# A change to a kernel

A Trainium2 kernel in raw Bass. Each change is traced through the code before it is run; then its result is given, and at the end why.

## The inputs

From the reference program:

~~~python
kernel_name = 'mk_decoder_preln_d1_seqx_r4_2e1123'
~~~

The reference program's inputs, by name, type and shape:

~~~text
x: float32 [32, 112, 256]
ctx_1024: float32 [32, 375, 256]
mask_BxSxS2_ik1: int32 [32, 112, 375]
L0_attn_norm1_w: float32 [256]
L0_attn_Wq: float32 [256, 256]
L0_attn_Wk: float32 [256, 256]
L0_attn_Wv: float32 [256, 256]
L0_attn_beta_w: float32 [256, 1]
L0_attn_beta_b: float32 [1]
L0_attn_Wo: float32 [256, 256]
L0_attn_alpha_logit: float32 [256]
L0_attn_norm2_w: float32 [256]
L0_attn_w_gate: float32 [256, 512]
L0_attn_w_up: float32 [256, 512]
L0_attn_w_down: float32 [512, 256]
L0_xattn_wq: float32 [256, 256]
L0_xattn_wk: float32 [256, 256]
L0_xattn_wv: float32 [256, 256]
L0_xattn_w_out: float32 [256, 256]
L0_ffn_gate_w: float32 [6, 256]
L0_ffn_gate_b: float32 [6]
L0_ffn_ew1: float32 [6, 256, 256]
L0_ffn_ew2: float32 [6, 256, 256]
L0_ffn_ew3: float32 [6, 256, 256]
L0_ffn_fc1: float32 [256, 256]
L0_ffn_fc2: float32 [256, 256]
L0_ffn_fc3: float32 [256, 256]
~~~

## The kernel

This version passes the check below. Parts that the changes do not touch are left out, as marked.

~~~python
from contextlib import ExitStack
import numpy as np
import concourse.bass as bass
from concourse import mybir
ALU = mybir.AluOpType
ACT = mybir.ActivationFunctionType
F32 = mybir.dt.float32
F32R = mybir.dt.float32r
BF16 = mybir.dt.bfloat16
I32 = mybir.dt.int32
AX = mybir.AxisListType.X
P = 128
B, T, D = 32, 112, 256
S2 = 375
HEADS, HD = 16, 16
FF = 512
NE, EW = 6, 256
GB = 4
G = B // GB
GT = GB * T
DC = D // P
FC = FF // P
KC = 3
KP = S2 // KC
S2E = S2 + 1
LEVELS = (2, 4, 8, 16, 32, 64)
BIG = float(2 ** 40)
ROWS = 3 * HD
HPB = 4
LN_EPS, RMS_EPS = 1e-5, 1e-6
M_SLNEG, M_SUNEG, M_LE, M_B1, M_BT = 0, 1, 2, 3, 4
N_MASKS = 5 + len(LEVELS)
def shape_constants():
    t = np.arange(T)
    row, col = t[:, None], t[None, :]
# ... lines 36 to 47 left out
def decoder_layer(nc, io, out):
    with ExitStack() as ctx:
        def sb_in(scope):
            return lambda name, shape, dt=F32: scope.enter_context(nc.sbuf_tensor(name, shape, dt))
        def sem(name):
            return ctx.enter_context(nc.semaphore(name))
        sb = sb_in(ctx)
        psum = ctx.enter_context(nc.psum_tensor("psum", [P, 8, 512], F32))
        bank = [psum[:, i, :] for i in range(8)]
# ... lines 57 to 62 left out
        half = sb("neg_half", [T, 2, GB])
        xwq = sb("xwq_sb", [P, DC, D])
        xwk = sb("xwk_sb", [P, DC, D])
        xwv = sb("xwv_sb", [P, DC, D])
        xwo = sb("xwo_sb", [P, DC, D])
        router = sb("router_sb", [P, DC, NE])
        e1 = sb("e1_sb", [P, NE + 1, DC, EW])
        e3 = sb("e3_sb", [P, NE + 1, DC, EW])
        e2 = sb("e2_sb", [P, NE + 1, DC, D])
        stats = sb("stats", [T, GB, 6])
        mv = sb("mv", [T, GB, 2])
        rs = sb("rs", [T, 2, GB])
        small = sb("small", [T, 6, GB])
        with ExitStack() as scope:
            w1 = sb_in(scope)
# ... lines 78 to 132 left out
            rden = w2("rden", [T, HEADS, 1])
            on = w2("on", [T, HEADS, HD])
            onT = w2("onT", [P, DC, T])
        with ExitStack() as scope:
            w3 = sb_in(scope)
            h3 = w3("h3", [T, GB, D])
            h3T = w3("h3T", [P, DC, GT])
            logit = w3("logit", [T, GB, NE])
            prob = w3("prob", [T, GB, NE])
            cmp1 = w3("cmp1", [T, GB, NE, NE])
            rank = w3("rank", [T, GB, NE])
            wsum = w3("wsum", [T, GB, 1])
            gate = w3("gate", [T, GB, NE])
            sg3 = w3("sg3", [P, 2, GT])
            hid3 = w3("hid3", [P, 2, DC, GT])
        apart = {nc.gpsimd.engine: sem("pool_waited"), nc.vector.engine: sem("dve_waited")}
        names = """x_in w_in1 w_in2 w_in3 c_in setup_pool setup_dve setup_act alpha_t alpha_d
            stat1 var1 rs1 xn1 h1 ht_ps1 ht_act1 ht_dve1 q_ps k_ps v_ps q_sb va_sb v_scan tanh_b ksq kscale_a kscale_b kscale_c kscale
            kt_sb kT_ps vt_ps kT_sb vt_sb gram_ps aq_ps negs cmask tri0a tri0 aT_sb
            xps xsb tps_t tps_tt tri_up triT_up y_ps y_sb oT_ps oT_a oT_d wo_ps x1_sb x1_sq rms_a rms x_plus h2_sb h2t_ps h2t_a h2t_d
            g_ps u_ps silu hid_sb down_ps x_mlp""".split()
        s = {n: sem(n) for n in names}
        s2 = {n: sem("c_" + n) for n in """ctx0 ctx1 ready bn flags stat rs h hT_ps hT_sb q_ps q_hi q_lo k_ps k_hi k_lo v_ps v_sb qst0 qst1 kst0 kst1
            max_ps smax mt_ps negm negm_in sc_ps exp pv_done pv_ps pv_sb ot_ps rden on onT_ps onT_sb wo_ps x_new""".split()}
        s3 = {n: sem("e_" + n) for n in """stat rs h ht_ps ht_a ht_d lg_ps logit ex den prob cmp rank sel wsum gate g_ps u_ps silu hid d_ps x_new x_out""".split()}
        block = ctx.enter_context(nc.Block())
        def cols(j, width=T):
            return slice(j * width, (j + 1) * width)
        def head(stack, hd):
            return stack[:, hd % (HEADS // DC), hd // (HEADS // DC)]
        def over_rows(mask):
            return masks[:, mask, :].unsqueeze(1).broadcast_to([T, GB, T])
        def wait_apart(eng, semaphore, value):
            eng.wait_ge(semaphore, value)
            eng.sem_inc(apart[eng.engine], 1)
        def loaded(pair):
            return pair * 48 + 48
        def stacked(pair):
            return pair * 48 + 48
        @block.sync
        def _(sp):
            for g in range(G):
                sp.dma_start(x[:, g * GB:(g + 1) * GB, :], io["x"][g * GB:(g + 1) * GB].rearrange("b t d -> t b d")).then_inc(s["x_in"], 16)
            for tile, name in ((wq, "L0_attn_Wq"), (wk, "L0_attn_Wk"), (wv, "L0_attn_Wv"), (wo, "L0_attn_Wo"),
                               (wgate, "L0_attn_w_gate"), (wup, "L0_attn_w_up"), (wdown, "L0_attn_w_down")):
                sp.dma_start(tile[:], io[name].rearrange("(c p) n -> p c n", p=P)).then_inc(s["w_in1"], 16)
            sp.dma_start(wbeta[:], io["L0_attn_beta_w"]).then_inc(s["w_in1"], 16)
            for tile, name in ((xwq, "xwq"), (xwk, "xwk"), (xwv, "xwv"), (xwo, "xwo")):
                sp.dma_start(tile[:], io[name].rearrange("(c p) n -> p c n", p=P)).then_inc(s["w_in2"], 16)
            for tile, name in ((e1, "e1"), (e3, "e3"), (e2, "e2")):
                for e in range(NE + 1):
                    sp.dma_start(tile[:, e], io[name][e].rearrange("(c p) n -> p c n", p=P)).then_inc(s["w_in3"], 16)
            sp.dma_start(router[:], io["router"].rearrange("(c p) n -> p c n", p=P)).then_inc(s["w_in3"], 16)
            sp.wait_ge(s["x_mlp"], G)
            def load_context(pair, par):
                b = pair * 2 + par
                ready = s2["ctx0"] if par == 0 else s2["ctx1"]
                sp.dma_start(ctxT[:, par], io["ctxT"][bass.ds(b, 1)].rearrange("a (c p) k -> p (a c) k", p=P)).then_inc(ready, 16)
                sp.dma_start(maskq[:, par, :], io["mask"][bass.ds(b, 1)].rearrange("a q k -> (a q) k")).then_inc(ready, 16)
                sp.dma_start(maskk[:, par], io["maskT"][bass.ds(b, 1)].rearrange("a (c p) q -> p (a c) q", p=KP)).then_inc(ready, 16)
            def spread_heads(pair, par):
                b = pair * 2 + par
                for tile, src, r, ready, done in ((kst, khi, 0, "k_hi", "kst"), (kst, khi, 2, "k_hi", "kst"), (kst, klo, 1, "k_lo", "kst"),
                                                  (qst, qhi, 0, "q_hi", "qst"), (qst, qhi, 1, "q_hi", "qst"), (qst, qlo, 2, "q_lo", "qst")):
                    sp.wait_ge(s2[ready], b + 1)
                    dst = tile[par][r * HD:(r + 1) * HD]
                    sp.dma_start(dst.bitcast(F32), src[:].bitcast(F32)).then_inc(s2[f"{done}{par}"], 16)
            def spread_max(pair, par):
                b = pair * 2 + par
                sp.wait_ge(s2["negm"], b + 1)
                sp.dma_start(qst[par][ROWS:ROWS + 1].bitcast(F32), negm[:].bitcast(F32)).then_inc(s2["negm_in"], 16)
            load_context(0, 0)
            load_context(0, 1)
            sp.wait_ge(s2["ready"], 1)
            spread_heads(0, 0)
            def load_ahead(pair, par):
                b = pair * 2 + par
                sp.wait_ge(s2["v_ps"], b + 2)
                sp.wait_ge(s2["flags"], b + 2)
                load_context(pair + 1 + par, 1 - par)
            sp.wait_ge(s2["v_ps"], 1)
            sp.wait_ge(s2["flags"], 1)
            load_context(1, 0)
            spread_heads(0, 1)
# ... lines 217 to 223 left out
            load_ahead(last - 1, 0)
            spread_max(last - 1, 1)
            spread_heads(last, 0)
            spread_max(last, 0)
            spread_heads(last, 1)
            spread_max(last, 1)
            with sp.Fori(0, G) as g:
                sp.wait_ge(s3["x_new"], (g + 1) * (NE + 1))
                sp.dma_start(out[bass.ds(g * GB, GB)].rearrange("b t d -> t b d"), x[:, bass.ds(g * GB, GB), :]).then_inc(s3["x_out"], 16)
            sp.wait_ge(s3["x_out"], 16 * G)
        @block.gpsimd
        def _(pool):
            pool.dma_start(ident[:], io["ident"]).then_inc(s["c_in"], 16)
            pool.dma_start(masks[:], io["masks"]).then_inc(s["c_in"], 16)
            pool.dma_start(keep[:], io["keep"]).then_inc(s["c_in"], 16)
            for n, name in enumerate(("L0_attn_norm1_w", "L0_attn_norm2_w", "L0_attn_alpha_logit")):
                pool.dma_start(pcol[:, n, :], io[name]).then_inc(s["c_in"], 16)
            pool.dma_start(betab[:, 0:1], io["L0_attn_beta_b"].partition_broadcast(T)).then_inc(s["c_in"], 16)
            pool.dma_start(gateb[:], io["L0_ffn_gate_b"].partition_broadcast(T)).then_inc(s["c_in"], 16)
            nc.gpsimd.memset(half[:, 0, :], -0.5)
            nc.gpsimd.memset(half[:, 1, :], 0.5).then_inc(s["setup_pool"], 1)
            pool.wait_ge(s["setup_pool"], 1)
            with pool.Fori(0, G) as g:
                pool.wait_ge(s["var1"], g + 1)
                nc.gpsimd.tensor_tensor(rs[:], rs[:], half[:, 0:1, :].broadcast_to([T, 2, GB]), op=ALU.pow).then_inc(s["rs1"], 1)
                wait_apart(pool, s["tanh_b"], g + 1)
                nc.gpsimd.tensor_scalar(small[:, 0], small[:, 0], 0.5, 0.5, ALU.mult, ALU.add).then_inc(s["kscale_a"], 1)
                pool.wait_ge(s["kscale_a"], g + 1)
                nc.gpsimd.tensor_tensor(small[:, 1], small[:, 0], half[:, 1, :], op=ALU.pow)
                wait_apart(pool, s["ksq"], g + 1)
                nc.gpsimd.tensor_scalar(small[:, 2], small[:, 2], 1e-24, None, ALU.max).then_inc(s["kscale_b"], 1)
                pool.wait_ge(s["kscale_b"], g + 1)
                nc.gpsimd.tensor_tensor(small[:, 3], small[:, 2], half[:, 0, :], op=ALU.pow).then_inc(s["kscale_c"], 1)
                pool.wait_ge(s["kscale_c"], g + 1)
                nc.gpsimd.tensor_tensor(small[:, 4], small[:, 3], small[:, 1], op=ALU.mult).then_inc(s["kscale"], 1)
                pool.wait_ge(s["negs"], g + 1)
                for n in range(len(LEVELS)):
                    nc.gpsimd.tensor_tensor(cT[:, n], negT[:], over_rows(M_BT + 1 + n), op=ALU.mult).then_inc(s["cmask"], 1)
# ... lines 262 to 270 left out
            for part in (khi, klo):
                nc.gpsimd.memset(part[:, :, S2:S2E].bitcast(F32), 0.0)
            nc.gpsimd.tensor_scalar(negbig[:], ident[0:KP, 0:KP], -BIG, None, ALU.mult).then_inc(s2["ready"], 1)
            def mask_bias(pair, par):
                b = pair * 2 + par
                ready = s2["ctx0"] if par == 0 else s2["ctx1"]
                wait_apart(pool, ready, loaded(pair))
                nc.gpsimd.tensor_scalar(biasq[:, par, :], maskq[:, par, :], 1.0, -BIG, ALU.is_equal, ALU.mult)
                nc.gpsimd.tensor_scalar(flagk[:, par], maskk[:, par], 1.0, None, ALU.is_equal).then_inc(s2["flags"], 1)
            def rsqrt(b):
                pool.wait_ge(s2["stat"], b + 1)
                nc.gpsimd.tensor_tensor(rs[:, 0, 0:1], rs[:, 0, 0:1], half[:, 0, 0:1], op=ALU.pow).then_inc(s2["rs"], 1)
            for par in range(2):
                mask_bias(0, par)
                rsqrt(par)
            def two_ahead(pair, par):
                b = pair * 2 + par
                rsqrt(b + 2)
                pool.wait_ge(s2["sc_ps"], 6 * (b + 1))
                mask_bias(pair + 1, par)
            with pool.Fori(0, B // 2 - 2) as pair:
                for par in range(2):
                    two_ahead(pair, par)
            for par in range(2):
                two_ahead(B // 2 - 2, par)
            with pool.Fori(0, G) as g:
                pool.wait_ge(s3["stat"], g + 1)
                nc.gpsimd.tensor_tensor(rs[:, 0, :], rs[:, 0, :], half[:, 0, :], op=ALU.pow).then_inc(s3["rs"], 1)
        @block.tensor
        def _(pe):
            def transpose_in(src, b0, b1, done, last=True):
                for c in range(DC):
                    for j in range(GB):
                        mm = pe.transpose(bank[b0 if c == 0 else b1][:, cols(j)], src[:, j, cols(c, P)], ident[0:T, 0:T])
                mm.then_inc(done, 1)
            pe.wait_ge(s["c_in"], 16 * 8)
            pe.wait_ge(s["setup_dve"], 1)
            with pe.Fori(0, G) as g:
                pe.wait_ge(s["h1"], g + 1)
# ... lines 310 to 414 left out
            def transpose_h(pair, par):
                b = pair * 2 + par
                pe.wait_ge(s2["h"], b + 1)
                for c in range(DC):
                    mm = pe.transpose(bank[6][:, cols(c)], h2[:, cols(c, P)], ident[0:T, 0:T])
                mm.then_inc(s2["hT_ps"], 1)
            def project_q(pair, par):
                b = pair * 2 + par
                pe.wait_ge(s2["hT_sb"], b + 1)
                for m in range(DC):
                    for c in range(DC):
                        mm = pe.matmul(bank[6][:, (DC + m) * T:(DC + m + 1) * T], xwq[:, c, cols(m, P)], h2T[:, c], start=c == 0, stop=c == DC - 1)
                mm.then_inc(s2["q_ps"], 1)
# ... lines 428 to 444 left out
            def transpose_max(pair, par):
                b = pair * 2 + par
                pe.wait_ge(s2["smax"], HEADS * (b + 1))
                pe.transpose(bank[7][0:HEADS, 0:T], smax[:].rearrange("q h m -> q (h m)"), ident[0:T, 0:T]).then_inc(s2["mt_ps"], 1)
# ... lines 449 to 484 left out
            def transpose_on(pair, par):
                b = pair * 2 + par
                pe.wait_ge(s2["on"], b + 1)
                for c in range(DC):
                    mm = pe.transpose(bank[7][:, cols(c)], on[:].rearrange("q h d -> q (h d)")[:, cols(c, P)], ident[0:T, 0:T])
                mm.then_inc(s2["onT_ps"], 1)
            def project_out(pair, par):
                b = pair * 2 + par
                pe.wait_ge(s2["onT_sb"], b + 1)
                for c in range(DC):
                    mm = pe.matmul(bank[7][0:T, 0:D], onT[:, c], xwo[:, c], start=c == 0, stop=c == DC - 1)
                mm.then_inc(s2["wo_ps"], 1)
            def step(pair, par, ahead):
                b = pair * 2 + par
                nxt = (pair + par, 1 - par)
                scores(pair, par, 0)
                for n in range(1, 6):
                    scores(pair, par, n)
                    if n >= 2 and ahead >= 1:
                        row_max(*nxt, range(4 * (n - 2), 4 * (n - 2) + 2))
                    weighted_values(pair, par, n - 1)
                    if n >= 2 and ahead >= 1:
                        row_max(*nxt, range(4 * (n - 2) + 2, 4 * (n - 2) + 4))
                weighted_values(pair, par, 5)
                if ahead >= 2:
                    pe.wait_ge(s2["smax"], HEADS * (b + 2))
                    project_k(pair + 1, par, 0)
                if ahead >= 1:
                    if not (isinstance(b, int) and b == 0):
                        pe.wait_ge(s2["x_new"], b)
                    transpose_max(*nxt)
                if ahead >= 2:
                    project_k(pair + 1, par, 1)
                transpose_o(pair, par)
                if ahead >= 2:
                    transpose_h(pair + 1, par)
                    project_q(pair + 1, par)
                transpose_on(pair, par)
                if ahead >= 2:
                    project_v(pair + 1, par)
                project_out(pair, par)
# ... lines 526 to 538 left out
            step(0, 1, 2)
            with pe.Fori(1, B // 2 - 1) as pair:
                for par in range(2):
                    step(pair, par, 2)
            step(B // 2 - 1, 0, 1)
            step(B // 2 - 1, 1, 0)
            pe.wait_ge(s["w_in3"], 16 * (3 * (NE + 1) + 1))
            with pe.Fori(0, G) as g:
                pe.wait_ge(s3["h"], g + 1)
                transpose_in(h3, 0, 1, s3["ht_ps"])
                pe.wait_ge(s3["ht_a"], g + 1)
                pe.wait_ge(s3["ht_d"], g + 1)
                for j in range(GB):
                    for c in range(DC):
                        mm = pe.matmul(bank[2][0:T, cols(j, NE)], h3T[:, c, cols(j)], router[:, c], start=c == 0, stop=c == DC - 1)
                mm.then_inc(s3["lg_ps"], 1)
                def expand(e):
                    for m in range(DC):
                        it = DC * e + m
                        if it >= 2:
                            pe.wait_ge(s3["silu"], DC * (NE + 1) * g + it - 1)
                        for c in range(DC):
                            mm = pe.matmul(bank[4 + it % 2][:, 0:GT], e1[:, e, c, cols(m, P)], h3T[:, c], start=c == 0, stop=c == DC - 1)
                        mm.then_inc(s3["g_ps"], 1)
                        if it >= 2:
                            pe.wait_ge(s3["hid"], DC * (NE + 1) * g + it - 1)
                        for c in range(DC):
                            mm = pe.matmul(bank[6 + it % 2][:, 0:GT], e3[:, e, c, cols(m, P)], h3T[:, c], start=c == 0, stop=c == DC - 1)
                        mm.then_inc(s3["u_ps"], 1)
                def contract(e):
                    pe.wait_ge(s3["hid"], DC * (NE + 1) * g + DC * (e + 1))
                    if e == 0:
                        pe.wait_ge(s3["logit"], g + 1)
                    if e >= 2:
                        pe.wait_ge(s3["x_new"], (NE + 1) * g + e - 1)
                    for j in range(GB):
                        for c in range(DC):
                            mm = pe.matmul(bank[2 * (e % 2) + j // 2][0:T, cols(j % 2, D)], hid3[:, e % 2, c, cols(j)], e2[:, e, c], start=c == 0, stop=c == DC - 1)
                    mm.then_inc(s3["d_ps"], 1)
                expand(0)
                for e in range(1, NE + 1):
                    expand(e)
                    contract(e - 1)
                contract(NE)
        @block.scalar
        def _(act):
            act.wait_ge(s["c_in"], 16 * 8)
            nc.scalar.activation(pcol[:, 3, :], pcol[:, 2, :], ACT.Tanh, scale=0.5).then_inc(s["alpha_t"], 1)
            nc.scalar.mul(betab[:, 1:2], betab[:, 0:1], 0.5).then_inc(s["setup_act"], 1)
            act.wait_ge(s["setup_act"], 1)
            act.wait_ge(s["alpha_d"], 2)
            with act.Fori(0, G) as g:
                act.wait_ge(s["ht_ps1"], g + 1)
                nc.scalar.copy(hT[:, 0], bank[0][:, 0:GT]).then_inc(s["ht_act1"], 1)
                act.wait_ge(s["q_ps"], g + 1)
                for m in range(DC):
# ... lines 595 to 658 left out
            def negate_max(pair, par):
                b = pair * 2 + par
                act.wait_ge(s2["mt_ps"], b + 1)
                nc.scalar.mul(negm[:], bank[7][0:HEADS, 0:T], -1.0).then_inc(s2["negm"], 1)
            def step(pair, par, ahead):
                b = pair * 2 + par
                for n in range(6):
                    act.wait_ge(s2["sc_ps"], 6 * b + n + 1)
                    act.wait_ge(s2["pv_done"], 6 * b + n + 1)
                    nc.scalar.activation(pr[n % 2][:].rearrange("k (u i) q -> k u (i q)", u=2), psum[0:KP, 2 * (n % 2):2 * (n % 2) + 2, 0:GT], ACT.Exp,
                                         scale=1.0 / HD ** 0.5).then_inc(s2["exp"], 1)
                act.wait_ge(s2["pv_done"], 6 * b + 8)
                nc.scalar.copy(pv[:], bank[6][:, 0:GT]).then_inc(s2["pv_sb"], 1)
                if ahead >= 1:
                    negate_max(pair + par, 1 - par)
                if ahead >= 2:
                    split_projections(pair + 1, par, "k")
                act.wait_ge(s2["onT_ps"], b + 1)
                nc.scalar.copy(onT[:], bank[7][:, 0:2 * T]).then_inc(s2["onT_sb"], 1)
                if ahead >= 2:
                    split_projections(pair + 1, par, "v")
# ... lines 680 to 685 left out
            negate_max(0, 0)
            with act.Fori(0, B // 2 - 1) as pair:
                for par in range(2):
                    step(pair, par, 2)
            step(B // 2 - 1, 0, 1)
            step(B // 2 - 1, 1, 0)
            with act.Fori(0, G) as g:
                act.wait_ge(s3["ht_ps"], g + 1)
                nc.scalar.copy(h3T[:, 0], bank[0][:, 0:GT]).then_inc(s3["ht_a"], 1)
                act.wait_ge(s3["logit"], g + 1)
                nc.scalar.activation(prob[:], logit[:], ACT.Exp, scale=-1.0).then_inc(s3["ex"], 1)
                for it in range(DC * (NE + 1)):
                    act.wait_ge(s3["g_ps"], DC * (NE + 1) * g + it + 1)
                    if it >= 2:
                        act.wait_ge(s3["hid"], DC * (NE + 1) * g + it - 1)
                    nc.scalar.activation(sg3[:, it % 2], bank[4 + it % 2][:, 0:GT], ACT.Silu).then_inc(s3["silu"], 1)
        @block.vector
        def _(dve):
            dve.wait_ge(s["c_in"], 16 * 8)
            dve.wait_ge(s["w_in1"], 16 * 8)
            for c in range(DC):
                for w in (wq[:, c], wk[:, c], wv[:, c], wbeta[:, c:c + 1]):
                    nc.vector.tensor_scalar(w, w, pcol[:, 0, c:c + 1], None, ALU.mult)
                for w in (wgate[:, c], wup[:, c]):
                    last = nc.vector.tensor_scalar(w, w, pcol[:, 1, c:c + 1], None, ALU.mult)
            last.then_inc(s["setup_dve"], 1)
            dve.wait_ge(s["alpha_t"], 1)
            nc.vector.tensor_scalar(alpha[:, 0], pcol[:, 3], 0.5, 0.5, ALU.mult, ALU.add)
            nc.vector.tensor_scalar(alpha[:, 1], pcol[:, 3], -0.5, 0.5, ALU.mult, ALU.add).then_inc(s["alpha_d"], 1)
            dve.wait_ge(s["alpha_d"], 1)
            for c in range(DC):
                last = nc.vector.tensor_scalar(decay[:, c], keep[:], alpha[:, 1, c:c + 1], None, ALU.mult)
            last.then_inc(s["alpha_d"], 1)
            dve.wait_ge(s["alpha_d"], 2)
            dve.wait_ge(s["x_in"], 16 * G)
            def group_stats(g, done):
                for j in range(GB):
                    nc.vector.bn_stats(out=stats[:, j], in_=x[:, bass.ds(g * GB + j, 1), :].rearrange("t a d -> t (a d)")).then_inc(done, 1)
                wait_apart(dve, done, (GB + 1) * g + GB)
                for j in range(GB):
                    last = nc.vector.bn_aggr(out=mv[:, j], in_=stats[:, j])
                last.then_inc(done, 1)
                dve.wait_ge(done, (GB + 1) * (g + 1))
            with dve.Fori(0, G) as g:
                group_stats(g, s["stat1"])
# ... lines 731 to 761 left out
                NL = len(LEVELS)
# ... lines 763 to 800 left out
            def x_row(b):
                return x[:, bass.ds(b, 1), :].rearrange("t a d -> t (a d)")
# ... lines 803 to 807 left out
                nc.vector.tensor_scalar(rs[:, 0, 0:1], mv[:, 0, 1:2], LN_EPS, None, ALU.add).then_inc(s2["stat"], 1)
# ... lines 809 to 812 left out
            def low_k(pair, par):
                b = pair * 2 + par
                dve.wait_ge(s2["k_hi"], b + 1)
                for m in range(DC):
                    last = nc.vector.tensor_tensor(klo[:, m, 0:S2], bank[4 + m][:, 0:S2], khi[:, m, 0:S2].bitcast(F32), op=ALU.subtract)
                last.then_inc(s2["k_lo"], 1)
            def low_q(pair, par):
                b = pair * 2 + par
                dve.wait_ge(s2["q_hi"], b + 1)
                nc.vector.tensor_tensor(qlo[:], bank[6][:, 2 * T:4 * T].rearrange("p (m q) -> p m q", m=DC), qhi[:].bitcast(F32), op=ALU.subtract).then_inc(s2["q_lo"], 1)
# ... lines 823 to 831 left out
            def normalise_heads(b):
                dve.wait_ge(s2["ot_ps"], b + 1)
                o = bank[7][0:T, :].rearrange("q (h d) -> q h d", h=HEADS)
                nc.vector.reciprocal(rden[:], o[:, :, HD:HD + 1]).then_inc(s2["rden"], 1)
                dve.wait_ge(s2["rden"], b + 1)
                nc.vector.tensor_tensor(on[:], o[:, :, 0:HD], rden[:].broadcast_to([T, HEADS, HD]), op=ALU.mult).then_inc(s2["on"], 1)
            def add_row(b):
                dve.wait_ge(s2["wo_ps"], b + 1)
                nc.vector.tensor_tensor(x_row(b), x_row(b), bank[7][0:T, 0:D], op=ALU.add).then_inc(s2["x_new"], 1)
            def step(pair, par, ahead):
                b = pair * 2 + par
                if ahead >= 2:
                    normalise(b + 2)
                if ahead >= 1:
                    maxima(pair + par, 1 - par)
                normalise_heads(b)
                if ahead >= 2:
                    low_k(pair + 1, par)
                    low_q(pair + 1, par)
                add_row(b)
# ... lines 852 to 855 left out
            maxima(0, 0)
            with dve.Fori(0, B // 2 - 1) as pair:
                for par in range(2):
                    step(pair, par, 2)
            step(B // 2 - 1, 0, 1)
            step(B // 2 - 1, 1, 0)
            dve.wait_ge(s2["x_new"], B)
            with dve.Fori(0, G) as g:
                for j in range(GB):
                    nc.vector.bn_stats(out=stats[:, j], in_=x[:, bass.ds(g * GB + j, 1), :].rearrange("t a d -> t (a d)"))
                nc.vector.memset(junk[:, 0, 0:1], 0.0).then_inc(s3["den"], 1)
                wait_apart(dve, s3["den"], 3 * g + 1)
                for j in range(GB):
                    last = nc.vector.bn_aggr(out=mv[:, j], in_=stats[:, j])
                last.then_inc(s3["den"], 1)
                dve.wait_ge(s3["den"], 3 * g + 2)
                nc.vector.tensor_scalar(rs[:, 0, :], mv[:, :, 1], LN_EPS, None, ALU.add).then_inc(s3["stat"], 1)
                dve.wait_ge(s3["rs"], g + 1)
                for j in range(GB):
                    row = x[:, bass.ds(g * GB + j, 1), :].rearrange("t a d -> t (a d)")
                    last = nc.vector.tensor_scalar(h3[:, j], row, mv[:, j, 0:1], rs[:, 0, j:j + 1], ALU.subtract, ALU.mult)
                last.then_inc(s3["h"], 1)
                dve.wait_ge(s3["ht_ps"], g + 1)
                nc.vector.tensor_copy(h3T[:, 1], bank[1][:, 0:GT]).then_inc(s3["ht_d"], 1)
                dve.wait_ge(s3["lg_ps"], g + 1)
                nc.vector.tensor_tensor(logit[:], bank[2][0:T, 0:GB * NE].rearrange("t (j e) -> t j e", j=GB), gateb[:].unsqueeze(1).broadcast_to([T, GB, NE]), op=ALU.add).then_inc(s3["logit"], 1)
                dve.wait_ge(s3["ex"], g + 1)
                nc.vector.tensor_scalar(prob[:], prob[:], 1.0, None, ALU.add).then_inc(s3["prob"], 1)
                dve.wait_ge(s3["prob"], 2 * g + 1)
                nc.vector.reciprocal(prob[:], prob[:]).then_inc(s3["prob"], 1)
                dve.wait_ge(s3["prob"], 2 * g + 2)
                for e in range(NE):
                    mine = prob[:, :, e:e + 1]
                    if e > 0:
                        nc.vector.tensor_tensor(cmp1[:, :, e, 0:e], prob[:, :, 0:e], mine.broadcast_to([T, GB, e]), op=ALU.is_ge)
                    last = nc.vector.tensor_tensor(cmp1[:, :, e, e:NE], prob[:, :, e:NE], mine.broadcast_to([T, GB, NE - e]), op=ALU.is_gt)
                last.then_inc(s3["cmp"], 1)
                dve.wait_ge(s3["cmp"], g + 1)
                nc.vector.tensor_reduce(rank[:], cmp1[:], AX, ALU.add).then_inc(s3["rank"], 1)
                dve.wait_ge(s3["rank"], g + 1)
                nc.vector.scalar_tensor_tensor(out=gate[:], in0=rank[:], scalar=2.0, in1=prob[:], op0=ALU.is_lt, op1=ALU.mult).then_inc(s3["sel"], 1)
                dve.wait_ge(s3["sel"], g + 1)
                nc.vector.tensor_reduce(wsum[:], gate[:], AX, ALU.add).then_inc(s3["wsum"], 1)
                dve.wait_ge(s3["wsum"], 3 * g + 1)
                nc.vector.tensor_scalar(wsum[:], wsum[:], 1e-8, None, ALU.add).then_inc(s3["wsum"], 1)
                dve.wait_ge(s3["wsum"], 3 * g + 2)
                nc.vector.reciprocal(wsum[:], wsum[:]).then_inc(s3["wsum"], 1)
                dve.wait_ge(s3["wsum"], 3 * g + 3)
                nc.vector.tensor_tensor(gate[:], gate[:], wsum[:].broadcast_to([T, GB, NE]), op=ALU.mult).then_inc(s3["gate"], 1)
                dve.wait_ge(s3["gate"], g + 1)
                def hidden(e):
                    for m in range(DC):
                        it = DC * e + m
                        dve.wait_ge(s3["silu"], DC * (NE + 1) * g + it + 1)
                        dve.wait_ge(s3["u_ps"], DC * (NE + 1) * g + it + 1)
                        if e >= 2 and m == 0:
                            dve.wait_ge(s3["d_ps"], (NE + 1) * g + e - 1)
                        nc.vector.tensor_tensor(hid3[:, e % 2, m], sg3[:, it % 2], bank[6 + it % 2][:, 0:GT], op=ALU.mult).then_inc(s3["hid"], 1)
                def accumulate(e):
                    dve.wait_ge(s3["d_ps"], (NE + 1) * g + e + 1)
                    if e > 0:
                        dve.wait_ge(s3["x_new"], (NE + 1) * g + e)
                    for j in range(GB):
                        row = x[:, bass.ds(g * GB + j, 1), :].rearrange("t a d -> t (a d)")
                        part = bank[2 * (e % 2) + j // 2][0:T, cols(j % 2, D)]
                        if e < NE:
                            last = nc.vector.scalar_tensor_tensor(out=row, in0=part, scalar=gate[:, j, e:e + 1], in1=row, op0=ALU.mult, op1=ALU.add)
                        else:
                            last = nc.vector.tensor_tensor(row, row, part, op=ALU.add)
                    last.then_inc(s3["x_new"], 1)
                hidden(0)
                for e in range(1, NE + 1):
                    hidden(e)
                    accumulate(e - 1)
                accumulate(NE)
                nc.vector.memset(junk[:, 0, 0:1], 0.0).then_inc(s3["den"], 1)
                dve.wait_ge(s3["den"], 3 * g + 3)
def kernel(**inputs):
    import concourse.bacc as bacc
    from concourse.bass_utils import run_bass_kernel_spmd
    f = {n: np.ascontiguousarray(a) for n, a in inputs.items()}
    heads_last = (2, 8, HD)
    def split_heads(w):
        return np.ascontiguousarray(w.T.reshape(D, *heads_last).transpose(0, 1, 3, 2).reshape(D, D))
    arrays = {n: f[n] for n in (
        "x", "L0_attn_norm1_w", "L0_attn_Wq", "L0_attn_Wk", "L0_attn_Wv", "L0_attn_beta_w", "L0_attn_beta_b", "L0_attn_Wo",
        "L0_attn_alpha_logit", "L0_attn_norm2_w", "L0_attn_w_gate", "L0_attn_w_up", "L0_attn_w_down", "L0_ffn_gate_b")}
    for n in ("L0_attn_beta_w", "L0_attn_norm1_w", "L0_attn_norm2_w", "L0_attn_alpha_logit"):
        arrays[n] = np.ascontiguousarray(f[n].reshape(DC, P).T)
    arrays["mask"] = f["mask_BxSxS2_ik1"]
    arrays["maskT"] = np.ascontiguousarray(f["mask_BxSxS2_ik1"].transpose(0, 2, 1))
    arrays["ctxT"] = np.ascontiguousarray(f["ctx_1024"].transpose(0, 2, 1))
    arrays["xwq"] = split_heads(f["L0_xattn_wq"])
    arrays["xwk"] = split_heads(f["L0_xattn_wk"])
    arrays["xwv"] = np.ascontiguousarray(f["L0_xattn_wv"].T)
    arrays["xwo"] = np.ascontiguousarray(f["L0_xattn_w_out"].T)
    arrays["router"] = np.ascontiguousarray(f["L0_ffn_gate_w"].T)
    arrays["e1"] = np.ascontiguousarray(np.concatenate([f["L0_ffn_ew1"].transpose(0, 2, 1), f["L0_ffn_fc1"].T[None]]))
    arrays["e3"] = np.ascontiguousarray(np.concatenate([f["L0_ffn_ew3"].transpose(0, 2, 1), f["L0_ffn_fc2"].T[None]]))
    arrays["e2"] = np.ascontiguousarray(np.concatenate([f["L0_ffn_ew2"].transpose(0, 2, 1), f["L0_ffn_fc3"].T[None]]))
    arrays.update(shape_constants())
    nc = bacc.Bacc("TRN2", target_bir_lowering=False, num_devices=1)
    io = {n: nc.dram_tensor(f"in_{n}", a.shape, mybir.dt.from_np(a.dtype), kind="ExternalInput").ap() for n, a in arrays.items()}
    out = nc.dram_tensor("out", (B, T, D), F32, kind="ExternalOutput").ap()
    decoder_layer(nc, io, out)
    r = run_bass_kernel_spmd(nc, [{f"in_{n}": a for n, a in arrays.items()}], core_ids=[0])
    return r.results[0]["out"]
~~~

## The check

Each version is built for the chip and then run in the instruction-level simulator with its race detector on. The run must end, and the outputs must be finite and agree with the reference within bounds. A version can fail by a data race, a semaphore race, a deadlock, NaN or inf, wrong values, a read of memory that it has not written, or a refusal by the build. The simulator fills memory that was never written with NaN and refuses most reads of bytes that still belong to an earlier tile.

## Change 1, to the kernel above

~~~diff
--- before.py
+++ after.py
@@ -23,9 +23,12 @@
 KC = 3
 KP = S2 // KC
 S2E = S2 + 1
+HPG = DC * (NE + 1)
+FRONT = 4
 LEVELS = (2, 4, 8, 16, 32, 64)
 BIG = float(2 ** 40)
 ROWS = 3 * HD
+STAGES = 4
 HPB = 4
 LN_EPS, RMS_EPS = 1e-5, 1e-6
 M_SLNEG, M_SUNEG, M_LE, M_B1, M_BT = 0, 1, 2, 3, 4
@@ -66,9 +69,7 @@
         xwv = sb("xwv_sb", [P, DC, D])
         xwo = sb("xwo_sb", [P, DC, D])
         router = sb("router_sb", [P, DC, NE])
-        e1 = sb("e1_sb", [P, NE + 1, DC, EW])
-        e3 = sb("e3_sb", [P, NE + 1, DC, EW])
-        e2 = sb("e2_sb", [P, NE + 1, DC, D])
+        stage = sb("stage", [P, STAGES, DC, EW])
         stats = sb("stats", [T, GB, 6])
         mv = sb("mv", [T, GB, 2])
         rs = sb("rs", [T, 2, GB])
@@ -136,7 +137,12 @@
         with ExitStack() as scope:
             w3 = sb_in(scope)
             h3 = w3("h3", [T, GB, D])
-            h3T = w3("h3T", [P, DC, GT])
+            h3hi = w3("h3hi", [P, DC, GT], F32R)
+            h3lo = w3("h3lo", [P, DC, GT], F32R)
+            ehi = [w3(f"ehi{i}", [P, NE + 1, DC, EW], F32R) for i in range(3)]
+            elo = [w3(f"elo{i}", [P, NE + 1, DC, EW], F32R) for i in range(3)]
+            rhi = w3("rhi", [P, DC, NE], F32R)
+            rlo = w3("rlo", [P, DC, NE], F32R)
             logit = w3("logit", [T, GB, NE])
             prob = w3("prob", [T, GB, NE])
             cmp1 = w3("cmp1", [T, GB, NE, NE])
@@ -144,7 +150,9 @@
             wsum = w3("wsum", [T, GB, 1])
             gate = w3("gate", [T, GB, NE])
             sg3 = w3("sg3", [P, 2, GT])
-            hid3 = w3("hid3", [P, 2, DC, GT])
+            hid3 = w3("hid3", [P, 2, GT])
+            hid3hi = w3("hid3hi", [P, 2, DC, GT], F32R)
+            hid3lo = w3("hid3lo", [P, 2, DC, GT], F32R)
         apart = {nc.gpsimd.engine: sem("pool_waited"), nc.vector.engine: sem("dve_waited")}
         names = """x_in w_in1 w_in2 w_in3 c_in setup_pool setup_dve setup_act alpha_t alpha_d
             stat1 var1 rs1 xn1 h1 ht_ps1 ht_act1 ht_dve1 q_ps k_ps v_ps q_sb va_sb v_scan tanh_b ksq kscale_a kscale_b kscale_c kscale
@@ -154,7 +162,7 @@
         s = {n: sem(n) for n in names}
         s2 = {n: sem("c_" + n) for n in """ctx0 ctx1 ready bn flags stat rs h hT_ps hT_sb q_ps q_hi q_lo k_ps k_hi k_lo v_ps v_sb qst0 qst1 kst0 kst1
             max_ps smax mt_ps negm negm_in sc_ps exp pv_done pv_ps pv_sb ot_ps rden on onT_ps onT_sb wo_ps x_new""".split()}
-        s3 = {n: sem("e_" + n) for n in """stat rs h ht_ps ht_a ht_d lg_ps logit ex den prob cmp rank sel wsum gate g_ps u_ps silu hid d_ps x_new x_out""".split()}
+        s3 = {n: sem("e_" + n) for n in """bn stat rs h ht_ps ht_hi ht_lo lg_ps logit ex prob cmp rank sel wsum gate g_ps u_ps silu hid hid_hi hid_lo d_ps x_new x_out r_hi r_lo w_hi w_lo""".split()}
         block = ctx.enter_context(nc.Block())
         def cols(j, width=T):
             return slice(j * width, (j + 1) * width)
@@ -179,10 +187,11 @@
             sp.dma_start(wbeta[:], io["L0_attn_beta_w"]).then_inc(s["w_in1"], 16)
             for tile, name in ((xwq, "xwq"), (xwk, "xwk"), (xwv, "xwv"), (xwo, "xwo")):
                 sp.dma_start(tile[:], io[name].rearrange("(c p) n -> p c n", p=P)).then_inc(s["w_in2"], 16)
-            for tile, name in ((e1, "e1"), (e3, "e3"), (e2, "e2")):
-                for e in range(NE + 1):
-                    sp.dma_start(tile[:, e], io[name][e].rearrange("(c p) n -> p c n", p=P)).then_inc(s["w_in3"], 16)
             sp.dma_start(router[:], io["router"].rearrange("(c p) n -> p c n", p=P)).then_inc(s["w_in3"], 16)
+            def load_expert(k):
+                sp.dma_start(stage[:, k % STAGES], io[f"e{1 + k % 3}"][k // 3].rearrange("(c p) n -> p c n", p=P)).then_inc(s["w_in3"], 16)
+            for k in range(STAGES):
+                load_expert(k)
             sp.wait_ge(s["x_mlp"], G)
             def load_context(pair, par):
                 b = pair * 2 + par
@@ -227,6 +236,9 @@
             spread_max(last, 0)
             spread_heads(last, 1)
             spread_max(last, 1)
+            for k in range(STAGES, 3 * (NE + 1)):
+                sp.wait_ge(s3["w_lo"], k - STAGES + 1)
+                load_expert(k)
             with sp.Fori(0, G) as g:
                 sp.wait_ge(s3["x_new"], (g + 1) * (NE + 1))
                 sp.dma_start(out[bass.ds(g * GB, GB)].rearrange("b t d -> t b d"), x[:, bass.ds(g * GB, GB), :]).then_inc(s3["x_out"], 16)
@@ -293,9 +305,22 @@
                     two_ahead(pair, par)
             for par in range(2):
                 two_ahead(B // 2 - 2, par)
-            with pool.Fori(0, G) as g:
+            def rsqrt_group(g):
                 pool.wait_ge(s3["stat"], g + 1)
                 nc.gpsimd.tensor_tensor(rs[:, 0, :], rs[:, 0, :], half[:, 0, :], op=ALU.pow).then_inc(s3["rs"], 1)
+            pool.wait_ge(s2["x_new"], B)
+            rsqrt_group(0)
+            pool.wait_ge(s["w_in3"], 16)
+            nc.gpsimd.tensor_copy(rhi[:], router[:]).then_inc(s3["r_hi"], 1)
+            pool.wait_ge(s3["r_hi"], 1)
+            nc.gpsimd.tensor_tensor(rlo[:], router[:], rhi[:].bitcast(F32), op=ALU.subtract).then_inc(s3["r_lo"], 1)
+            for k in range(3 * (NE + 1)):
+                pool.wait_ge(s["w_in3"], 16 * (k + 2))
+                nc.gpsimd.tensor_copy(ehi[k % 3][:, k // 3], stage[:, k % STAGES]).then_inc(s3["w_hi"], 1)
+                pool.wait_ge(s3["w_hi"], k + 1)
+                nc.gpsimd.tensor_tensor(elo[k % 3][:, k // 3], stage[:, k % STAGES], ehi[k % 3][:, k // 3].bitcast(F32), op=ALU.subtract).then_inc(s3["w_lo"], 1)
+            with pool.Fori(1, G) as g:
+                rsqrt_group(g)
         @block.tensor
         def _(pe):
             def transpose_in(src, b0, b1, done, last=True):
@@ -542,44 +567,56 @@
                     step(pair, par, 2)
             step(B // 2 - 1, 0, 1)
             step(B // 2 - 1, 1, 0)
-            pe.wait_ge(s["w_in3"], 16 * (3 * (NE + 1) + 1))
-            with pe.Fori(0, G) as g:
+            def expand(g, e):
+                for m in range(DC):
+                    it = DC * e + m
+                    for w, b0, done, left in ((0, 4, "g_ps", "silu"), (1, 6, "u_ps", "hid")):
+                        if m == 0:
+                            pe.wait_ge(s3["w_lo"], 3 * e + w + 1)
+                        if it >= 2:
+                            pe.wait_ge(s3[left], HPG * g + it - 1)
+                        parts = [(wp[w][:, e, c, cols(m, P)], hp[:, c]) for wp, hp in ((ehi, h3hi), (elo, h3hi), (ehi, h3lo)) for c in range(DC)]
+                        for n, (wp, hp) in enumerate(parts):
+                            mm = pe.matmul(bank[b0 + it % 2][:, 0:GT], wp, hp, start=n == 0, stop=n == len(parts) - 1)
+                        mm.then_inc(s3[done], 1)
+            def contract(g, e):
+                pe.wait_ge(s3["w_lo"], 3 * e + 3)
+                pe.wait_ge(s3["hid_lo"], HPG * g + DC * (e + 1))
+                if e >= 1:
+                    pe.wait_ge(s3["x_new"], (NE + 1) * g + e)
+                for j in range(GB):
+                    parts = [(hp[:, e % 2, c, cols(j)], wp[2][:, e, c]) for hp, wp in ((hid3hi, ehi), (hid3hi, elo), (hid3lo, ehi)) for c in range(DC)]
+                    for n, (hp, wp) in enumerate(parts):
+                        mm = pe.matmul(bank[j // 2][0:T, cols(j % 2, D)], hp, wp, start=n == 0, stop=n == len(parts) - 1)
+                mm.then_inc(s3["d_ps"], 1)
+            def transpose_group(g):
                 pe.wait_ge(s3["h"], g + 1)
-                transpose_in(h3, 0, 1, s3["ht_ps"])
-                pe.wait_ge(s3["ht_a"], g + 1)
-                pe.wait_ge(s3["ht_d"], g + 1)
-                for j in range(GB):
-                    for c in range(DC):
-                        mm = pe.matmul(bank[2][0:T, cols(j, NE)], h3T[:, c, cols(j)], router[:, c], start=c == 0, stop=c == DC - 1)
+                if not (isinstance(g, int) and g == 0):
+                    pe.wait_ge(s3["logit"], g)
+                transpose_in(h3, 2, 3, s3["ht_ps"])
+            def route(g):
+                pe.wait_ge(s3["ht_lo"], g + 1)
+                pe.wait_ge(s3["r_lo"], 1)
+                for j in range(GB):
+                    parts = [(hp[:, c, cols(j)], rp[:, c]) for hp, rp in ((h3hi, rhi), (h3hi, rlo), (h3lo, rhi)) for c in range(DC)]
+                    for n, (hp, rp) in enumerate(parts):
+                        mm = pe.matmul(bank[2][0:T, cols(j, NE)], hp, rp, start=n == 0, stop=n == len(parts) - 1)
                 mm.then_inc(s3["lg_ps"], 1)
-                def expand(e):
-                    for m in range(DC):
-                        it = DC * e + m
-                        if it >= 2:
-                            pe.wait_ge(s3["silu"], DC * (NE + 1) * g + it - 1)
-                        for c in range(DC):
-                            mm = pe.matmul(bank[4 + it % 2][:, 0:GT], e1[:, e, c, cols(m, P)], h3T[:, c], start=c == 0, stop=c == DC - 1)
-                        mm.then_inc(s3["g_ps"], 1)
-                        if it >= 2:
-                            pe.wait_ge(s3["hid"], DC * (NE + 1) * g + it - 1)
-                        for c in range(DC):
-                            mm = pe.matmul(bank[6 + it % 2][:, 0:GT], e3[:, e, c, cols(m, P)], h3T[:, c], start=c == 0, stop=c == DC - 1)
-                        mm.then_inc(s3["u_ps"], 1)
-                def contract(e):
-                    pe.wait_ge(s3["hid"], DC * (NE + 1) * g + DC * (e + 1))
-                    if e == 0:
-                        pe.wait_ge(s3["logit"], g + 1)
-                    if e >= 2:
-                        pe.wait_ge(s3["x_new"], (NE + 1) * g + e - 1)
-                    for j in range(GB):
-                        for c in range(DC):
-                            mm = pe.matmul(bank[2 * (e % 2) + j // 2][0:T, cols(j % 2, D)], hid3[:, e % 2, c, cols(j)], e2[:, e, c], start=c == 0, stop=c == DC - 1)
-                    mm.then_inc(s3["d_ps"], 1)
-                expand(0)
+            def experts(g, ahead):
+                expand(g, 0)
                 for e in range(1, NE + 1):
-                    expand(e)
-                    contract(e - 1)
-                contract(NE)
+                    expand(g, e)
+                    contract(g, e - 1)
+                    if ahead and e == FRONT:
+                        transpose_group(g + 1)
+                contract(g, NE)
+                if ahead:
+                    route(g + 1)
+            transpose_group(0)
+            route(0)
+            with pe.Fori(0, G - 1) as g:
+                experts(g, True)
+            experts(G - 1, False)
         @block.scalar
         def _(act):
             act.wait_ge(s["c_in"], 16 * 8)
@@ -689,16 +726,35 @@
                     step(pair, par, 2)
             step(B // 2 - 1, 0, 1)
             step(B // 2 - 1, 1, 0)
-            with act.Fori(0, G) as g:
+            def high_h(g):
                 act.wait_ge(s3["ht_ps"], g + 1)
-                nc.scalar.copy(h3T[:, 0], bank[0][:, 0:GT]).then_inc(s3["ht_a"], 1)
+                if not (isinstance(g, int) and g == 0):
+                    act.wait_ge(s3["u_ps"], HPG * g)
+                nc.scalar.copy(h3hi[:], psum[:, 2:4, 0:GT]).then_inc(s3["ht_hi"], 1)
+            def high_hidden(g, it):
+                e, m = it // DC, it % DC
+                act.wait_ge(s3["hid"], HPG * g + it + 1)
+                if e >= 2:
+                    act.wait_ge(s3["d_ps"], (NE + 1) * g + e - 1)
+                nc.scalar.copy(hid3hi[:, e % 2, m], hid3[:, it % 2]).then_inc(s3["hid_hi"], 1)
+            def experts(g, ahead):
                 act.wait_ge(s3["logit"], g + 1)
                 nc.scalar.activation(prob[:], logit[:], ACT.Exp, scale=-1.0).then_inc(s3["ex"], 1)
-                for it in range(DC * (NE + 1)):
-                    act.wait_ge(s3["g_ps"], DC * (NE + 1) * g + it + 1)
+                for it in range(HPG):
+                    act.wait_ge(s3["g_ps"], HPG * g + it + 1)
                     if it >= 2:
-                        act.wait_ge(s3["hid"], DC * (NE + 1) * g + it - 1)
+                        act.wait_ge(s3["hid"], HPG * g + it - 1)
                     nc.scalar.activation(sg3[:, it % 2], bank[4 + it % 2][:, 0:GT], ACT.Silu).then_inc(s3["silu"], 1)
+                    if it >= 1:
+                        high_hidden(g, it - 1)
+                high_hidden(g, HPG - 1)
+                if ahead:
+                    high_h(g + 1)
+            act.wait_ge(s2["x_new"], B)
+            high_h(0)
+            with act.Fori(0, G - 1) as g:
+                experts(g, True)
+            experts(G - 1, False)
         @block.vector
         def _(dve):
             dve.wait_ge(s["c_in"], 16 * 8)
@@ -859,26 +915,23 @@
                     step(pair, par, 2)
             step(B // 2 - 1, 0, 1)
             step(B // 2 - 1, 1, 0)
-            dve.wait_ge(s2["x_new"], B)
-            with dve.Fori(0, G) as g:
-                for j in range(GB):
-                    nc.vector.bn_stats(out=stats[:, j], in_=x[:, bass.ds(g * GB + j, 1), :].rearrange("t a d -> t (a d)"))
-                nc.vector.memset(junk[:, 0, 0:1], 0.0).then_inc(s3["den"], 1)
-                wait_apart(dve, s3["den"], 3 * g + 1)
-                for j in range(GB):
-                    last = nc.vector.bn_aggr(out=mv[:, j], in_=stats[:, j])
-                last.then_inc(s3["den"], 1)
-                dve.wait_ge(s3["den"], 3 * g + 2)
+            def normalise_group(g):
+                group_stats(g, s3["bn"])
                 nc.vector.tensor_scalar(rs[:, 0, :], mv[:, :, 1], LN_EPS, None, ALU.add).then_inc(s3["stat"], 1)
                 dve.wait_ge(s3["rs"], g + 1)
+                if not (isinstance(g, int) and g == 0):
+                    dve.wait_ge(s3["ht_ps"], g)
                 for j in range(GB):
                     row = x[:, bass.ds(g * GB + j, 1), :].rearrange("t a d -> t (a d)")
                     last = nc.vector.tensor_scalar(h3[:, j], row, mv[:, j, 0:1], rs[:, 0, j:j + 1], ALU.subtract, ALU.mult)
                 last.then_inc(s3["h"], 1)
-                dve.wait_ge(s3["ht_ps"], g + 1)
-                nc.vector.tensor_copy(h3T[:, 1], bank[1][:, 0:GT]).then_inc(s3["ht_d"], 1)
+            def low_h(g):
+                dve.wait_ge(s3["ht_hi"], g + 1)
+                nc.vector.tensor_tensor(h3lo[:], psum[:, 2:4, 0:GT], h3hi[:].bitcast(F32), op=ALU.subtract).then_inc(s3["ht_lo"], 1)
+            def add_gate_bias(g):
                 dve.wait_ge(s3["lg_ps"], g + 1)
                 nc.vector.tensor_tensor(logit[:], bank[2][0:T, 0:GB * NE].rearrange("t (j e) -> t j e", j=GB), gateb[:].unsqueeze(1).broadcast_to([T, GB, NE]), op=ALU.add).then_inc(s3["logit"], 1)
+            def gates(g):
                 dve.wait_ge(s3["ex"], g + 1)
                 nc.vector.tensor_scalar(prob[:], prob[:], 1.0, None, ALU.add).then_inc(s3["prob"], 1)
                 dve.wait_ge(s3["prob"], 2 * g + 1)
@@ -903,33 +956,52 @@
                 dve.wait_ge(s3["wsum"], 3 * g + 3)
                 nc.vector.tensor_tensor(gate[:], gate[:], wsum[:].broadcast_to([T, GB, NE]), op=ALU.mult).then_inc(s3["gate"], 1)
                 dve.wait_ge(s3["gate"], g + 1)
-                def hidden(e):
-                    for m in range(DC):
-                        it = DC * e + m
-                        dve.wait_ge(s3["silu"], DC * (NE + 1) * g + it + 1)
-                        dve.wait_ge(s3["u_ps"], DC * (NE + 1) * g + it + 1)
-                        if e >= 2 and m == 0:
-                            dve.wait_ge(s3["d_ps"], (NE + 1) * g + e - 1)
-                        nc.vector.tensor_tensor(hid3[:, e % 2, m], sg3[:, it % 2], bank[6 + it % 2][:, 0:GT], op=ALU.mult).then_inc(s3["hid"], 1)
-                def accumulate(e):
-                    dve.wait_ge(s3["d_ps"], (NE + 1) * g + e + 1)
-                    if e > 0:
-                        dve.wait_ge(s3["x_new"], (NE + 1) * g + e)
-                    for j in range(GB):
-                        row = x[:, bass.ds(g * GB + j, 1), :].rearrange("t a d -> t (a d)")
-                        part = bank[2 * (e % 2) + j // 2][0:T, cols(j % 2, D)]
-                        if e < NE:
-                            last = nc.vector.scalar_tensor_tensor(out=row, in0=part, scalar=gate[:, j, e:e + 1], in1=row, op0=ALU.mult, op1=ALU.add)
-                        else:
-                            last = nc.vector.tensor_tensor(row, row, part, op=ALU.add)
-                    last.then_inc(s3["x_new"], 1)
-                hidden(0)
-                for e in range(1, NE + 1):
-                    hidden(e)
-                    accumulate(e - 1)
-                accumulate(NE)
-                nc.vector.memset(junk[:, 0, 0:1], 0.0).then_inc(s3["den"], 1)
-                dve.wait_ge(s3["den"], 3 * g + 3)
+            def hidden(g, it):
+                dve.wait_ge(s3["silu"], HPG * g + it + 1)
+                dve.wait_ge(s3["u_ps"], HPG * g + it + 1)
+                if it >= 2:
+                    dve.wait_ge(s3["hid_lo"], HPG * g + it - 1)
+                nc.vector.tensor_tensor(hid3[:, it % 2], sg3[:, it % 2], bank[6 + it % 2][:, 0:GT], op=ALU.mult).then_inc(s3["hid"], 1)
+            def low_hidden(g, it):
+                e, m = it // DC, it % DC
+                dve.wait_ge(s3["hid_hi"], HPG * g + it + 1)
+                nc.vector.tensor_tensor(hid3lo[:, e % 2, m], hid3[:, it % 2], hid3hi[:, e % 2, m].bitcast(F32), op=ALU.subtract).then_inc(s3["hid_lo"], 1)
+            def accumulate(g, e):
+                dve.wait_ge(s3["d_ps"], (NE + 1) * g + e + 1)
+                if e > 0:
+                    dve.wait_ge(s3["x_new"], (NE + 1) * g + e)
+                for j in range(GB):
+                    row = x[:, bass.ds(g * GB + j, 1), :].rearrange("t a d -> t (a d)")
+                    part = bank[j // 2][0:T, cols(j % 2, D)]
+                    if e < NE:
+                        last = nc.vector.scalar_tensor_tensor(out=row, in0=part, scalar=gate[:, j, e:e + 1], in1=row, op0=ALU.mult, op1=ALU.add)
+                    else:
+                        last = nc.vector.tensor_tensor(row, row, part, op=ALU.add)
+                last.then_inc(s3["x_new"], 1)
+            def experts(g, ahead):
+                add_gate_bias(g)
+                for it in range(HPG):
+                    e, m = it // DC, it % DC
+                    hidden(g, it)
+                    if it >= 1:
+                        low_hidden(g, it - 1)
+                    if it == 1:
+                        gates(g)
+                    if m == 1 and e >= 1:
+                        accumulate(g, e - 1)
+                    if ahead and it == DC * FRONT - 1:
+                        normalise_group(g + 1)
+                low_hidden(g, HPG - 1)
+                if ahead:
+                    low_h(g + 1)
+                accumulate(g, NE)
+                dve.wait_ge(s3["x_new"], (NE + 1) * (g + 1))
+            dve.wait_ge(s2["x_new"], B)
+            normalise_group(0)
+            low_h(0)
+            with dve.Fori(0, G - 1) as g:
+                experts(g, True)
+            experts(G - 1, False)
 def kernel(**inputs):
     import concourse.bacc as bacc
     from concourse.bass_utils import run_bass_kernel_spmd
~~~

### Trace

1. The diff, hunk by hunk.
 - Constants: `HPG` = 14, `FRONT` = 4, `STAGES` = 4.
 - Base SBUF: `e1`, `e3`, `e2` go and `stage` [128, 4, 2, 256] arrives.
 - Scope 3: `h3hi/h3lo`, three `ehi`, three `elo`, `rhi/rlo`, `hid3` with two slots, `hid3hi/hid3lo`.
 - Semaphores: `s3` gains `bn`, `ht_hi`, `ht_lo`, `hid_hi`, `hid_lo`, `r_*`, `w_*` and loses `den`, `ht_a`, `ht_d`.
 - SP: router first, then `load_expert(0..3)`; loads 4..20 follow the attention, gated by `w_lo`.
 - Pool: waits for `x_new` 32, first rsqrt, router split, 21 expert splits, then the other rsqrts.
 - PE: three-part products, banks 0-1 for down, 2-3 for transposes, 4-7 for g/u.
 - ACT: `high_h`, `high_hidden`.
 - DVE: `normalise_group`, `low_h`, `low_hidden`, and `accumulate` on banks 0-1.

2. Space. `ehi` and `elo` take 6 × 14336 = 86016 bytes per partition, `stage` 8192, and the removed tensors give back 43008. Scope 3 totals about 119 KB and starts where earlier scopes were released. The visible base (`x` 32768, xattn weights 8192, `stage` 8192) is small enough that about 208 KiB is not near. Some base lines are left out, so no exact total is possible, but nothing printed points to a shortage.

3. Can scope 3 writes hit live scope 2 bytes? Pool, ACT and DVE each wait for `s2["x_new"]` 32 first. The last `add_row` follows `wo_ps`, which follows `onT_sb` and all scores. PE reaches scope 3 through `s3["h"]`. These waits close it.

4. Router and stage loads: what does `s["w_in3"]` count? SP issues the router DMA, then loads 0, 1, 2, 3, each `.then_inc(s["w_in3"], 16)`, with no wait among them. Five DMAs are in flight together, total 80. Pool runs `pool.wait_ge(s["w_in3"], 16)` before reading `router`, then `16 * (k + 2)`: 32 for k=0, 48, 64, 80. Only 80 is the full count of what has been issued. The Trainium skill's page on DMA states that up to 16 engines each add their own 1, that completion is not FIFO per issuing engine, and that two DMAs in flight on one semaphore can fill each other's count. So, by the count alone, 16 can be met by, say, four engines of the router and twelve increments of stage loads.

5. Does an earlier wait close that? Pool's `x_new` 32 is far later in time, and nobody waits for `w_in3` at 80 before Pool's wait at 16. The old PE wait for all 22 loads was removed. Time alone is not an order. The old printed DMA waits take whole totals: `x_in` at `16 * G`, `w_in1` at 128, `ctx0/ctx1` at multiples of 48 with separate parities. The new waits are partial.

6. Middle trips. SP issues load 4 at `w_lo` ≥ 1, load 5 at `w_lo` ≥ 2. At k=4 Pool waits for 96 after `w_lo` 4, so loads 4 to 7 may all be outstanding. Value 96 = 80 + 16 can be met by increments of any of them. The last, k=20, waits for 352, the complete total, and is sound. The ambiguity therefore holds for k=4 up to 19 as well. It is a wait that different increments can meet.

7. Which matrix lands in which slot? `load_expert(k)` reads `io[f"e{1 + k % 3}"][k // 3]`: k=0 gives e1, k=1 gives e2, k=2 gives e3. Pool writes `ehi[k % 3]`, so `ehi[1]` holds e2 and `ehi[2]` holds e3. In `expand`, `(1, 6, "u_ps", "hid")` takes `ehi[1]` for the up product; the old code took `e3` there. `contract` takes `wp[2]`, now e3, where the old code took `e2`. The host still builds `arrays["e2"]` from `ew2`/`fc3` and `arrays["e3"]` from `ew3`/`fc2`. All are [256, 256] per expert, so nothing refuses. The up and down matrices are exchanged, and the output is finite and wrong on every schedule, if the run gets to the comparison.

8. Stage reuse. Load k waits for `w_lo` k-3, which means the split of k-4 has finished both reads of slot k % 4. Closed.

9. PSUM banks. `transpose_group(g+1)` waits for `logit` g+1 before writing bank 2; bank 3 was last read by `low_h(g)`, and `route(g)` waited for `ht_lo`. `contract(g, e)` for e ≥ 1 waits for `x_new` 7g+e. For e=0 of the next group, `hid_lo` 14(g+1)+2 comes after DVE's `accumulate(g, NE)` and its final `x_new` wait. Closed.

10. Hidden buffers. `hidden(it)` waits for `hid_lo` it-1, so slot it % 2 is free of both readers. At a group's start, the last down product had waited for all 14 `hid_lo`, and `accumulate` for that product. `hid3hi` reuse at e=2 waits for `d_ps` 7g+1, the product of e=0. `high_h(g+1)` waits for `u_ps` 14(g+1), the last reader of `h3hi`. These close.

11. Cycles. At it=7 DVE does `accumulate(2)`, then `normalise_group(g+1)`, which needs `rs`. Pool reaches `rsqrt_group(1)` after 21 splits, which depend only on SP loads, themselves gated by `w_lo`. PE's transpose sits after `contract(3)`, which needs `hid_lo` for it=7 and `x_new` for e=2. DVE produces `low_hidden(7)` at it=8; `hidden(8)` needs PE `expand(4)`, issued before `contract(3)`. No cycle.

12. Operands. F32R tiles are written by Pool, ACT and DVE copies and subtractions, with Pool on SBUF only. DVE's `low_h` has one PSUM input. Legal as far as printed.

13. Weighing. Two faults stand: partial-count waits on `w_in3` with several DMAs outstanding, reached at Pool's wait for 16 when the run enters the expert phase, and exchanged e2/e3, certain but seen only when outputs are compared. With the race detector on, the first should stop the run before the comparison. Should the detector treat one queue's DMAs as ordered, wrong values would remain. The forecast is a semaphore race.

Verdict before the run: it fails with a semaphore race (chance of passing: 2 in 100).

### Result

The version failed with a semaphore race.

~~~text
SemaphoreRace: Pool (I-446) waits for semaphore $105 w_in3 >= 96, which can be met by SP (I-231) (incremented it to 96) and also by SP (I-235) (incremented it to 128): on hardware the wait may pass after either.
~~~

## Trying a fix

Step 6 found it: at k=4 Pool waits for 96, which load 4 (I-231) supplies, while load 6 (I-235, to 128) may be outstanding too. Each stage slot needs its own count; step 4's waits share the cure. Step 7's exchanged e2/e3 is mended too.

~~~diff
--- before.py
+++ after.py
@@ -164,4 +164,5 @@
             max_ps smax mt_ps negm negm_in sc_ps exp pv_done pv_ps pv_sb ot_ps rden on onT_ps onT_sb wo_ps x_new""".split()}
         s3 = {n: sem("e_" + n) for n in """bn stat rs h ht_ps ht_hi ht_lo lg_ps logit ex prob cmp rank sel wsum gate g_ps u_ps silu hid hid_hi hid_lo d_ps x_new x_out r_hi r_lo w_hi w_lo""".split()}
+        staged = [sem(f"e_staged{i}") for i in range(STAGES)]
         block = ctx.enter_context(nc.Block())
         def cols(j, width=T):
@@ -190,5 +191,5 @@
             sp.dma_start(router[:], io["router"].rearrange("(c p) n -> p c n", p=P)).then_inc(s["w_in3"], 16)
             def load_expert(k):
-                sp.dma_start(stage[:, k % STAGES], io[f"e{1 + k % 3}"][k // 3].rearrange("(c p) n -> p c n", p=P)).then_inc(s["w_in3"], 16)
+                sp.dma_start(stage[:, k % STAGES], io[("e1", "e3", "e2")[k % 3]][k // 3].rearrange("(c p) n -> p c n", p=P)).then_inc(staged[k % STAGES], 16)
             for k in range(STAGES):
                 load_expert(k)
@@ -316,5 +317,5 @@
             nc.gpsimd.tensor_tensor(rlo[:], router[:], rhi[:].bitcast(F32), op=ALU.subtract).then_inc(s3["r_lo"], 1)
             for k in range(3 * (NE + 1)):
-                pool.wait_ge(s["w_in3"], 16 * (k + 2))
+                pool.wait_ge(staged[k % STAGES], 16 * (k // STAGES + 1))
                 nc.gpsimd.tensor_copy(ehi[k % 3][:, k // 3], stage[:, k % STAGES]).then_inc(s3["w_hi"], 1)
                 pool.wait_ge(s3["w_hi"], k + 1)
~~~

The router alone now counts on w_in3. Load k+4 follows w_lo k+1, hence Pool's wait for load k, so no slot semaphore has two loads in flight. ehi[1] now holds e3 and ehi[2] holds e2, as expand and contract expect. Four semaphores are added; the named ones come to 143. Left risks are the left-out lines, the precision of the three-part products and a later fault hidden so far; the printed waits of the expert phase close. Chance of passing: 86 in 100.

The patched version passed the check.

The run confirms that the partial-count race is gone and that the outputs agree; the patched version was not run on a chip. The patch cures the fault: each wait on a slot's semaphore asks for all the loads issued so far on it, and four slots may still load ahead. The e2/e3 hunk was not tested alone, so no run shows which values the exchange gave. The check that passed called for no other mending.

## Why change 1 failed

The deciding rule is on the Trainium skill's DMA page: up to 16 engines finish independently, and two DMAs in flight on one semaphore can fill each other's count. The later load's increment is ordered neither after Pool's wait nor after the increments that it counted. A chip would be harmed: Pool could split `stage` slot 0 before that slot's load has fully landed. The passing kernel waited once, for the total of 352.

The trace in hindsight. The forecast was right. Steps 4 and 6 decided it; step 6 named the reported value. Step 13 is wrong about the report where it puts the fault "reached at Pool's wait for 16": the message names a later wait, the one at k=4. Step 4's 80 is the full count only until load 4 is issued: at the k=3 wait for 80, `w_lo` may already be 3 and loads 4 to 6 may be in flight. The checker reported nothing at 16 to 80; why is not shown. Step 7's second fault is real in the code: `ehi[1]` received e2 and `ehi[2]` e3. The patched version lacks it, through `("e1", "e3", "e2")[k % 3]`. Step 2 rested on left-out base lines; the patched version, with the same tensors, settles space for the build.

To carry over. When one wait for the total of many DMAs is split into waits per load, check for each wait which other loads on that semaphore may be in flight; a load that is ordered neither after the wait nor after the increments that it counts can help to fill the count, and then the count does not identify the load that landed.
